# A change to a kernel

A Trainium2 kernel in Tile for eight cores. Each change is traced through the code before it is run; then its result is given, and at the end why.

## The inputs

From the reference program:

~~~python
kernel_name = 'mk_adj_preln_d2_adj_r2_659172'
_drawn_inputs = setup_float32
def setup_float32(seed: int=0):
    np.random.seed(seed)
    _w = jnp.asarray
    def _rec_inputs():
        import jax
        import jax.numpy as jnp
        _gk = jax.random.key(0)
        x = -0.0005207 + 1.001 * jax.random.normal(jax.random.fold_in(_gk, 1), (8192, 128), jnp.float32)
        _a = jax.random.bernoulli(jax.random.fold_in(_gk, 2), 0.00195312, (8192, 8192))
        _a = jnp.logical_or(_a, jnp.swapaxes(_a, -1, -2))
        _a = jnp.logical_or(_a, jnp.eye(8192, dtype=bool))
        _af = _a.astype(jnp.float32)
        adj = _af
        return (x, adj)
    x, adj = _rec_inputs()
    def _L0_gnn_setup():
        import jax, jax.numpy as jnp
        import numpy as np
        N = 4096
        D = 128
        ALPHA = 0.2
        NEG_INF = -9000000000000000.0
        key = jax.random.key(0)
        k1, k2, k3, k4, k5, k6 = jax.random.split(key, 6)
        inputs = jax.random.normal(k1, (N, D), dtype=jnp.float32)
        adj = (jax.random.uniform(k2, (N, N)) < 32.0 / N).astype(jnp.float32)
        adj = jnp.maximum(adj, jnp.eye(N, dtype=jnp.float32))
        cmt_weight = jax.random.uniform(k3, (N, 1), dtype=jnp.float32)
        W = jax.random.normal(k4, (D, D), dtype=jnp.float32) * (1.0 / np.sqrt(D))
        a1 = jax.random.normal(k5, (D, 1), dtype=jnp.float32) * 0.1
        a2 = jax.random.normal(k6, (D, 1), dtype=jnp.float32) * 0.1
        return {'inputs': inputs, 'adj': adj, 'cmt_weight': cmt_weight, 'W': W, 'a1': a1, 'a2': a2}
    _L0_gnn_all = _L0_gnn_setup()
    _L0_gnn_in = {k: v for k, v in _L0_gnn_all.items() if k in ('cmt_weight', 'W', 'a1', 'a2')}
    del _L0_gnn_all
    def _L1_gnn_setup():
        import jax, jax.numpy as jnp
        import numpy as np
        N = 10000
        D = 128
        F = 128
        K = F // 8
        key = jax.random.key(0)
        k1, k2, k3, k4, k5 = jax.random.split(key, 5)
        h = jax.random.normal(k1, (N, D), dtype=jnp.float32)
        adj = jax.random.uniform(k2, (N, N), dtype=jnp.float32)
        W1 = jax.random.normal(k3, (D, K), dtype=jnp.float32) * 0.05
        W2 = jax.random.normal(k4, (K, D, F), dtype=jnp.float32) * 0.05
        b = jax.random.normal(k5, (K, F), dtype=jnp.float32) * 0.05
        return {'h': h, 'adj': adj, 'W1': W1, 'W2': W2, 'b': b}
    _L1_gnn_all = _L1_gnn_setup()
    _L1_gnn_in = {k: v for k, v in _L1_gnn_all.items() if k in ('W1', 'W2', 'b')}
    del _L1_gnn_all
    return {'x': x, 'adj': adj, 'L0_gnn_cmt_weight': _L0_gnn_in['cmt_weight'], 'L0_gnn_W': _L0_gnn_in['W'], 'L0_gnn_a1': _L0_gnn_in['a1'], 'L0_gnn_a2': _L0_gnn_in['a2'], 'L1_gnn_W1': _L1_gnn_in['W1'], 'L1_gnn_W2': _L1_gnn_in['W2'], 'L1_gnn_b': _L1_gnn_in['b']}
def setup_float32(seed=0):
    import zlib
    import numpy as np
    out = dict(_drawn_inputs(seed))
    spreads = {}
    factors = {'L0_gnn_a1': 6.427, 'L1_gnn_b': 6.357}
    for name, (base, spread) in spreads.items():
        noise = np.random.default_rng([zlib.crc32(name.encode()), seed]).standard_normal(out[name].shape)
        drawn = base * np.exp(spread * noise) if base else spread * noise
        out[name] = jnp.asarray(drawn.astype(out[name].dtype))
    for name, factor in factors.items():
        out[name] = (out[name] * factor).astype(out[name].dtype)
    return out
def setup_inputs():
    return {k: jnp.asarray(v).astype(jnp.bfloat16) for k, v in setup_float32(0).items()}
~~~

## The kernel

This version passes the check below.

~~~python
from contextlib import ExitStack
from concourse import mybir
from concourse.masks import make_identity
BF = mybir.dt.bfloat16
F32 = mybir.dt.float32
A = mybir.AluOpType
AF = mybir.ActivationFunctionType
GROUPS = [list(range(8))]
R = 1024
D = 128
K = 16
NA = 6
NB = 2
WA = NA * 128
WB = NB * 128
EPS = 1e-5
TINY = 1e-32
SHIFT = 24.0
BIG = 2.0 ** 126
def input_shard_spec():
    rows = ("core_a", "core_b", "hbm")
    return {"x": (rows, None), "adj": (rows, None)}
def kernel(tc, ins, outs):
    nc = tc.nc
    x, adj, out = ins["x"], ins["adj"], outs[0]
    W, a1, a2 = ins["L0_gnn_W"], ins["L0_gnn_a1"], ins["L0_gnn_a2"]
    W1, W2, b = ins["L1_gnn_W1"], ins["L1_gnn_W2"], ins["L1_gnn_b"]
    unitsA = [(r, (th * 4 + j, th * 4 + j + 1), 0, WA) for th in range(2) for r in range(8) for j in (0, 2)]
    unitsB = [(r, tuple(range(4 * th, 4 * th + 4)), WA, WB) for th in range(2) for r in range(8)]
    units = unitsA + unitsB
    NUA, NU = len(unitsA), len(units)
    with ExitStack() as st:
        st.enter_context(tc.manual_schedule())
        cp = st.enter_context(tc.sbuf_pool(name="const", bufs=1))
        wp = st.enter_context(tc.sbuf_pool(name="work", bufs=2))
        natp = st.enter_context(tc.sbuf_pool(name="nat", bufs=1))
        adjp = st.enter_context(tc.sbuf_pool(name="adjt", bufs=1))
        ep = st.enter_context(tc.sbuf_pool(name="ew", bufs=1))
        tp_ = st.enter_context(tc.psum_pool(name="tps", bufs=1))
        accp = st.enter_context(tc.psum_pool(name="accps", bufs=1))
        NNAT = 9
        NQ = 64
        qorder = [q for q in range(NQ) if q < 32 or q % 4 != 3] + [q for q in range(32, NQ) if q % 4 == 3]
        qpos = {q: i for i, q in enumerate(qorder)}
        nat = {}
        def load(q):
            th, r, Tq = q // 32, (q // 4) % 8, q % 4
            t = natp.tile([128, 2, 512], BF, name=f"nat{q}", offset=(qpos[q] % NNAT) * 2048)
            j0 = r * R + th * 512
            nc.sync.dma_start(out=t[:], in_=adj[Tq * 256:(Tq + 1) * 256, j0:j0 + 512].rearrange("(p s) j -> p s j", s=2))
            nat[q] = t
        xs = cp.tile([128, 8, D], BF, name="xs", tag="xs")
        xr = x[:, :].rearrange("(T p s) d -> p T s d", p=128, s=2)
        Wext = cp.tile([128, 128], BF, name="Wext")
        for g in range(2):
            if g == 1:
                nc.sync.dma_start(out=Wext[:], in_=W[:, :])
            nc.sync.dma_start(out=xs[:, 4 * g:4 * g + 4, :].rearrange("p (T s) d -> p T s d", s=2), in_=xr[:, 2 * g:2 * g + 2])
        a12 = cp.tile([128, 2], BF, name="a12")
        nc.scalar.dma_start(out=a12[:, 1:2], in_=a2[:, :])
        nc.scalar.dma_start(out=a12[:, 0:1], in_=a1[:, :])
        nc.scalar.preload_act_table_set("natural_log_exp_and_others")
        for q in qorder[:NNAT]:
            load(q)
        ident = cp.tile([128, 128], BF, name="ident")
        make_identity(nc, ident[:])
        W1s = cp.tile([128, K], BF, name="W1s")
        W2s = cp.tile([128, K, 128], BF, name="W2s")
        bs = cp.tile([K, 128], BF, name="bs")
        def late_loads():
            nc.sync.dma_start(out=W1s[:], in_=W1[:, :])
            nc.sync.dma_start(out=W2s[:], in_=W2[:, :, :].rearrange("k c f -> c k f"))
            nc.sync.dma_start(out=bs[:], in_=b[:, :])
        eps_t = cp.tile([128, 1], F32, name="eps_t")
        nc.vector.memset(eps_t[:], EPS)
        sh_t = cp.tile([128, 1], F32, name="sh_t")
        nc.vector.memset(sh_t[:], -SHIFT)
        tiny = cp.tile([128, 128], BF, name="tiny")
        nc.vector.memset(tiny[:], TINY)
        mine = cp.tile([128, 9, 130], BF, name="mine", tag="m1")
        nc.vector.memset(mine[:, 8, 128:130], 8.0)
        Wp = cp.tile([128, 8, 9, 130], BF, name="Wp", tag="gather")
        c1 = tc.collective(replica_groups=GROUPS, shared_outs=[Wp[:]], sems=2)
        cc1 = c1.__enter__()
        adjT = {}
        msk = {}
        Pt = {}
        pT = {}
        rings = [0]
        def ring():
            rings[0] += 1
            return (rings[0] - 1) % 4
        def T_pe(q, tag):
            th, r, Tq = q // 32, (q // 4) % 8, q % 4
            if Tq == 0:
                adjT[r, th] = adjp.tile([128, 4, R], BF, name=f"aT{q}")
            ps = tp_.tile([128, 4, 256], BF, name="pT", tag=tag)
            for j in range(4):
                for i in range(2):
                    c = (j // 2) * 256 + j % 2
                    nc.tensor.transpose(ps[:, j, i * 128:(i + 1) * 128], nat[q][:, i, c:c + 255:2], ident[:])
            pT[q] = ps
        def T_evac(q, evac=nc.scalar.copy):
            th, r, Tq = q // 32, (q // 4) % 8, q % 4
            evac(adjT[r, th][:, :, Tq * 256:(Tq + 1) * 256], pT[q][:])
        def T(q, evac=nc.scalar.copy):
            T_pe(q, f"t{ring()}")
            T_evac(q, evac)
            if qpos[q] + NNAT < NQ:
                load(qorder[qpos[q] + NNAT])
        def aT(r, jt, lo, hi):
            return adjT[r, jt // 4][:, jt % 4, lo:hi]
        def unit_view(t, u):
            r, jts, lo, w = units[u]
            return t[:, 0:len(jts) * w].rearrange("p (a b) -> p a b", b=w)
        def mask_src(u):
            r, jts, lo, w = units[u]
            return adjT[r, jts[0] // 4][:, jts[0] % 4:jts[0] % 4 + len(jts), lo:lo + w]
        POFF, MOFF, USZ = 0, 4 * 3072, 3072
        def u_ts(u, n, slot):
            r, jts, lo, w = units[u]
            if n == 0:
                Pt[u] = ep.tile([128, 1536], BF, name=f"P{u}", offset=POFF + slot * USZ)
            nc.vector.tensor_scalar(Pt[u][:, n * w:(n + 1) * w], Rb[:, lo:lo + w], Wp[:, r, jts[n], 129:130], None, op0=A.max)
        def u_mask(u, act, slot):
            msk[u] = ep.tile([128, 1536], BF, name=f"msk{u}", offset=MOFF + slot * USZ)
            if act:
                nc.scalar.activation(unit_view(msk[u], u), mask_src(u), AF.Relu, scale=BIG)
            else:
                nc.vector.tensor_scalar(unit_view(msk[u], u), mask_src(u), 0.0, None, op0=A.is_gt)
        def u_tt(u, act, pool):
            r, jts, lo, w = units[u]
            nw = len(jts) * w
            (nc.gpsimd if pool else nc.vector).tensor_tensor(Pt[u][:, 0:nw], Pt[u][:, 0:nw], msk[u][:, 0:nw], op=A.min if act else A.mult)
        accA = [accp.tile([128, 3, 129], F32, name=f"acc0_{g}", tag=f"a{g}") for g in range(2)]
        accB = accp.tile([128, 2, 129], F32, name="acc0_2", tag="b")
        def acc0(ib):
            return accA[ib // 3][:, ib % 3, :] if ib < NA else accB[:, ib - NA, :]
        started = set()
        def MM(u):
            r, jts, lo, w = units[u]
            for n, jt in enumerate(jts):
                for i in range(w // 128):
                    ib = lo // 128 + i
                    bank = ib // 3
                    nc.tensor.matmul(acc0(ib), Pt[u][:, n * w + i * 128:n * w + (i + 1) * 128], Wp[:, r, jt, 0:129],
                                     start=bank not in started, stop=False, skip_group_check=True)
                    started.add(bank)
        hno = iter((0, 1))
        def ln_stats(src, nt):
            stats = wp.tile([128, nt, 6], F32, name="stats", tag="st")
            mv = wp.tile([128, nt, 2], F32, name="mv", tag="mv")
            rstd = wp.tile([128, nt], F32, name="rstd", tag="rs")
            for t in range(nt):
                nc.vector.bn_stats(stats[:, t, :], src(t))
            for t in range(nt):
                nc.vector.bn_aggr(mv[:, t, :], stats[:, t, :])
            return mv, rstd
        def ln_rstd(mv, rstd):
            nc.scalar.activation(rstd[:], mv[:, :, 1], AF.Ln, bias=eps_t[:, 0:1])
            nc.scalar.activation(rstd[:], rstd[:], AF.Exp, scale=-0.5)
        def ln_norm(src, nt, mv, rstd):
            if nt == 4:
                hn = ep.tile([128, nt, D], BF, name="hn", offset=MOFF + USZ + next(hno) * 1024)
            else:
                hn = wp.tile([128, nt, D], BF, name="hn", tag="hn")
            for t in range(nt):
                nc.vector.tensor_scalar(hn[:, t, :], src(t), mv[:, t, 0:1], rstd[:, t:t + 1], op0=A.subtract, op1=A.mult)
            return hn
        def ln_T(hn, nt, dst):
            ps = tp_.tile([128, nt * 128], BF, name="ph", tag=f"t{ring()}")
            for t in range(nt):
                nc.tensor.transpose(ps[:, t * 128:(t + 1) * 128], hn[:, t, :], ident[:])
            nc.scalar.activation(dst, ps[:], AF.Relu)
        hT = ep.tile([128, R], BF, name="hT", offset=MOFF + 2 * USZ)
        vq = cp.tile([128, 8], F32, name="vq")
        def proj(g):
            ps = tp_.tile([128, 4, 128], F32, name="pwh", tag=f"t{ring()}")
            pf = tp_.tile([128, 4], F32, name="pf", tag=f"t{ring()}")
            for t in range(4):
                nc.tensor.matmul(pf[:, t:t + 1], hT[:, (4 * g + t) * 128:(4 * g + t + 1) * 128], w2c[:], start=(t == 0), stop=(t == 3), skip_group_check=True)
            for t in range(4):
                nc.tensor.matmul(ps[:, t, :], hT[:, (4 * g + t) * 128:(4 * g + t + 1) * 128], Wext[:], start=(t == 0), stop=(t == 3), skip_group_check=True)
            nc.scalar.activation(vq[:, 4 * g:4 * g + 4], pf[:], AF.Exp, scale=0.2)
            nc.scalar.activation(mine[:, 4 * g:4 * g + 4, 129:130].rearrange("p a b -> p (a b)"), pf[:], AF.Exp, scale=0.8, bias=sh_t[:, 0:1])
            nc.vector.tensor_tensor(mine[:, 4 * g:4 * g + 4, 0:128], ps[:], vq[:, 4 * g:4 * g + 4].unsqueeze(2).to_broadcast([128, 4, 128]), op=A.mult)
            nc.vector.tensor_copy(mine[:, 4 * g:4 * g + 4, 128:129].rearrange("p a b -> p (a b)"), vq[:, 4 * g:4 * g + 4])
        def bcast(cc, sem, dst, src):
            return cc.remote_dma_broadcast_einops(dst, src, remote_sem=sem, repeat="R p t f -> S p R t f")
        s0 = lambda t: xs[:, t, :]
        s1 = lambda t: xs[:, 4 + t, :]
        mv0, rs0 = ln_stats(s0, 4)
        ln_rstd(mv0, rs0)
        mv1, rs1 = ln_stats(s1, 4)
        ln_rstd(mv1, rs1)
        psw = tp_.tile([128, 128], BF, name="psw", tag=f"t{ring()}")
        nc.tensor.transpose(psw[:], Wext[:], ident[:])
        WT = cp.tile([128, 128], BF, name="WT")
        nc.vector.tensor_copy(WT[:], psw[:])
        T(0)
        hn0 = ln_norm(s0, 4, mv0, rs0)
        psa = tp_.tile([128, 2], F32, name="psa", tag=f"t{ring()}")
        nc.tensor.matmul(psa[:], WT[:], a12[:], start=True, stop=True)
        ln_T(hn0, 4, hT[:, 0:512])
        w2c = cp.tile([128, 1], BF, name="w2c")
        nc.vector.tensor_copy(w2c[:], psa[:, 1:2])
        hn1 = ln_norm(s1, 4, mv1, rs1)
        w1bc = cp.tile([128, 128], BF, name="w1bc")
        nc.vector.tensor_copy(w1bc[:], psa[:, 0:1].to_broadcast([128, 128]))
        proj(0)
        inc0 = bcast(cc1, cc1.sems[0], Wp[:, :, 0:4, :], mine[:, 0:4, :])
        ln_T(hn1, 4, hT[:, 512:1024])
        T(1, nc.vector.tensor_copy)
        proj(1)
        T(2)
        pse = tp_.tile([128, 128], F32, name="pse", tag=f"t{ring()}")
        for t in range(8):
            nc.tensor.matmul(pse[:], hT[:, t * 128:(t + 1) * 128], Wext[:], start=(t == 0), stop=(t == 7))
        nc.vector.tensor_copy(mine[:, 8, 0:128], pse[:])
        inc1 = bcast(cc1, cc1.sems[1], Wp[:, :, 4:9, :], mine[:, 4:9, :])
        Rb = cp.tile([128, R], BF, name="Rb")
        for g in range(2):
            ps = tp_.tile([128, 512], F32, name="pr", tag=f"t{ring()}")
            nc.tensor.matmul(ps[:], w1bc[:], hT[:, g * 512:(g + 1) * 512], start=True, stop=True)
            nc.scalar.activation(Rb[:, g * 512:(g + 1) * 512], ps[:], AF.Exp, scale=-0.8, bias=sh_t[:, 0:1])
            nc.vector.tensor_scalar(Rb[:, g * 512:(g + 1) * 512], Rb[:, g * 512:(g + 1) * 512], 1.0, None, op0=A.min)
        cc1.wait_inc(cc1.sems[0], inc0, acquire=[Wp[:, :, 0:4, :]])
        cc1.wait_inc(cc1.sems[1], inc1, acquire=[Wp[:, :, 4:9, :]])
        esum = cp.tile([128, 129], BF, name="esum")
        x1 = None
        nodeT, h2T, px, Gs, sends, rec, lnst, hns, tmp, mxs = {}, {}, {}, {}, {}, {}, {}, {}, {}, {}
        KK = K // 2
        state = {}
        acc1 = []
        ops = []
        class Op:
            def __init__(self, eng, dur, prio, fn, deps=(), acq=None, reads=(), lat=None):
                self.eng, self.dur, self.prio, self.fn, self.acq, self.reads = eng, dur, prio, fn, acq, reads
                self.deps = [d for d in deps if d is not None]
                self.lat = {"PE": 0.25, "ACT": 0.17, "DVE": 0.14, "POOL": 0.16, "NET": 0.0, "SP": 2.1}[eng] if lat is None else lat
                self.start = self.end = self.slot = None
                self.left = 0
                for o in reads:
                    o.left += 1
                ops.append(self)
        def schedule(free_at, slots):
            free = dict(free_at)
            pool = {c: [(0.0, i) for i in range(n)] for c, n in slots.items()}
            todo = list(ops)
            order = []
            while todo:
                best = {}
                for o in todo:
                    if any(d.end is None for d in o.deps) or (o.acq and not pool[o.acq]):
                        continue
                    t = max([free[o.eng]] + [d.end + (d.lat if d.eng != o.eng else 0.0) for d in o.deps])
                    if o.acq:
                        t = max(t, min(pool[o.acq])[0])
                    k = best.get(o.eng)
                    if k is None:
                        best[o.eng] = [t, [(t, o)]]
                    else:
                        k[0] = min(k[0], t)
                        k[1].append((t, o))
                eng, (t0, cand) = min(best.items(), key=lambda e: e[1][0])
                t, o = min((c for c in cand if c[0] <= t0 + 0.02), key=lambda c: -c[1].prio)
                o.start, o.end = t, t + o.dur
                if o.acq:
                    e = min(pool[o.acq])
                    pool[o.acq].remove(e)
                    o.slot = e[1]
                free[eng] = o.end
                for w in o.reads:
                    w.left -= 1
                    w.last = max(getattr(w, "last", 0.0), o.end + o.lat)
                    if w.left == 0:
                        pool[w.acq].append((w.last, w.slot))
                order.append(o)
                todo.remove(o)
            return sorted(order, key=lambda o: o.start)
        evac_op = {}
        loads = {}
        for i, q in enumerate(qorder):
            if i < 3:
                evac_op[q] = None
                continue
            if i >= NNAT + 3:
                loads[q] = Op("SP", 0.79, 900 - i, lambda q=q: load(q), deps=[loads["pe", qorder[i - NNAT]]])
            t = Op("PE", 0.57, 600 - i, None, deps=[loads.get(q)], acq="t")
            loads["pe", q] = t
            t.fn = lambda q=q, t=t: T_pe(q, f"t{t.slot}")
            evac_op[q] = Op("ACT", 0.93, 600 - i, lambda q=q: T_evac(q), deps=[t], reads=[t])
        lateW = Op("SP", 3.0, 0, late_loads, deps=[loads[qorder[-1]]])
        Wdep = {}
        for th, t in ((0, 14.5), (1, 18.5)):
            Wdep[th] = Op("NET", 0.0, 0, lambda: None)
            Wdep[th].end = t
            ops.remove(Wdep[th])
        mmA, mmB, uop = [], [], {}
        for u, (r, jts, lo, w) in enumerate(units):
            isA = u < NUA
            n = u if isA else u - NUA
            th = jts[0] // 4
            g4 = 4 * (th * 8 + r)
            src = [evac_op[g4 + i] for i in ((0, 1, 2) if isA else (3,))]
            pool = (n % 2 == 1 and n < NUA - 3) if isA else (n % 2 == 1 and n < 14)
            act = not pool and (not isA or n >= 28)
            if pool and isA:
                lastpool = u
            pr = 900 - n if isA else 500 - n
            gate = [] if isA else [mmA[-4]]
            t1 = Op("DVE", 0.36 if isA else 0.22, pr, None, deps=[Wdep[th]] + gate, acq="P")
            t1.fn = lambda u=u, t=t1: u_ts(u, 0, t.slot)
            ts = [t1] + [Op("DVE", 0.36 if isA else 0.22, pr, lambda u=u, i=i: u_ts(u, i, None), deps=[t1]) for i in range(1, len(jts))]
            nw = len(jts) * w
            m = Op("ACT" if act else "DVE", 0.1 + nw * 0.00083 if act else 0.09 + nw * 0.00026, pr, None, deps=src + [t1], acq="m")
            m.fn = lambda u=u, m=m, a=act: u_mask(u, a, m.slot)
            t = uop[u] = Op("POOL" if pool else "DVE", nw * 0.00203 if pool else 0.1 + nw * 0.00053, pr, lambda u=u, a=act, p=pool: u_tt(u, a, p), deps=ts + [m], reads=[m])
            mm = Op("PE", 0.07 * nw / 128, pr, lambda u=u: MM(u), deps=[t], reads=[t1])
            (mmA if isA else mmB).append(mm)
        def f_esum():
            ps = tp_.tile([128, 129], F32, name="pes", tag=f"t{es.slot}")
            for r in range(8):
                nc.tensor.matmul(ps[:], ident[:], Wp[:, r, 8, 0:129], start=(r == 0), stop=(r == 7))
            state["pes"] = ps
        es = Op("PE", 0.57, 610, f_esum, deps=[mmA[20]], acq="t")
        es2 = Op("ACT", 0.25, 1000, lambda: nc.scalar.copy(esum[:], state["pes"][:]), deps=[es], reads=[es])
        def f_cx():
            c1.__exit__(None, None, None)
            state["Xp"] = [natp.tile([128, 8, 2, 128], BF, name=f"Xp{g}", offset=4096 * g) for g in range(4)]
            state["cx"] = tc.collective(replica_groups=GROUPS, shared_outs=[t[:] for t in state["Xp"]], sems=4)
            state["cc"] = state["cx"].__enter__()
        cxop = Op("POOL", 0.5, 2000, f_cx, deps=[loads["pe", qorder[-1]], uop[lastpool]])
        xalloc = []
        def f_tiny(ts):
            def f():
                for ib in ts:
                    nc.tensor.matmul(acc0(ib), tiny[:], esum[:], start=False, stop=True, skip_group_check=True)
                if not xalloc:
                    xalloc.append(cp.tile([128, 8, D], F32, name="x1", tag="m1"))
            return f
        def warm(n, prio, deps, tag):
            def f():
                wt = accp.tile([128, 512], F32, name="warm", tag=tag)
                for _ in range(n):
                    nc.tensor.matmul(wt[:], ident[:], Rb[:, 0:512], start=True, stop=True)
            return Op("PE", 0.28 * n, prio, f, deps=deps)
        tinyA = Op("PE", 0.42, 1000, f_tiny(range(6)), deps=mmA + [es2])
        tinyB = Op("PE", 0.14, 1000, f_tiny(range(6, 8)), deps=mmB + [es2])
        arrive, l1ops, node_op = {}, [], {}
        relu_op = {}
        pxe = {}
        def xv(g):
            return xalloc[0][:, 2 * g:2 * g + 2, :]
        def build_chain(g):
            pr = 1000 + 10 * (3 - g)
            ts = (2 * g, 2 * g + 1)
            tiny_op = tinyA if g < 3 else tinyB
            def f_recip():
                rec[g] = wp.tile([128, 2], F32, name="rec", tag="rec")
                for n, ib in enumerate(ts):
                    nc.vector.reciprocal(rec[g][:, n:n + 1], acc0(ib)[:, 128:129])
            def f_relu():
                for n, ib in enumerate(ts):
                    nc.scalar.activation(xalloc[0][:, ib, :], acc0(ib)[:, 0:128], AF.Relu, scale=rec[g][:, n:n + 1])
            def f_add():
                nc.vector.tensor_tensor(xv(g), xv(g), xs[:, 2 * g:2 * g + 2, :], op=A.add)
            def f_stats():
                lnst[g] = ln_stats(lambda t: xalloc[0][:, 2 * g + t, :], 2)
            def f_norm():
                hns[g] = ln_norm(lambda t: xalloc[0][:, 2 * g + t, :], 2, *lnst[g])
            def f_T():
                tmp[g] = tp_.tile([128, 256], BF, name="ph", tag=f"t{oT.slot}")
                for t in range(2):
                    nc.tensor.transpose(tmp[g][:, t * 128:(t + 1) * 128], hns[g][:, t, :], ident[:])
            def f_h2():
                h2T[g] = cp.tile([128, 256], BF, name=f"h2T{g}")
                nc.scalar.activation(h2T[g][:], tmp[g][:], AF.Relu)
            def f_node():
                state["pn", g] = tp_.tile([K, 256], F32, name="pn", tag=f"t{on.slot}")
                nc.tensor.matmul(state["pn", g][:], W1s[:], h2T[g][:], start=True, stop=True)
            def f_nodecp():
                nT = cp.tile([K, 256], BF, name=f"nodeT{g}")
                nc.scalar.copy(nT[:], state["pn", g][:])
                nodeT[ts[0]], nodeT[ts[1]] = nT[:, 0:128], nT[:, 128:256]
            o1 = Op("DVE", 0.16, pr, f_recip, deps=[tiny_op])
            relu_op[g] = Op("ACT", 0.52, pr, f_relu, deps=[o1])
            o2 = Op("DVE", 0.36, pr, f_add, deps=[relu_op[g]])
            o3 = Op("DVE", 0.72, pr, f_stats, deps=[o2])
            o4 = Op("ACT", 0.45, pr, lambda: ln_rstd(*lnst[g]), deps=[o3])
            o5 = Op("DVE", 0.54, pr, f_norm, deps=[o4])
            oT = Op("PE", 0.2, pr, f_T, deps=[o5], acq="t")
            oh = Op("ACT", 0.28, pr, f_h2, deps=[oT], reads=[oT])
            on = Op("PE", 0.14, pr - 5, f_node, deps=[oh, lateW], acq="t")
            oc = Op("ACT", 0.28, pr - 50, f_nodecp, deps=[on], reads=[on])
            node_op[g] = oc
            if g < 3:
                pxo = Op("PE", 0.0, pr, lambda: None, deps=[oh, cxop] + ([pxe[0]] if g == 2 else []), acq="t" if g == 1 else None, lat=0.0)
            else:
                pxo = Op("PE", 0.0, pr, lambda: None, deps=[oh, relu_op[3]], lat=0.0)
            def px_tile():
                if g == 1:
                    return tp_.tile([128, 2, 128], F32, name="px1", tag=f"t{pxo.slot}")
                return accp.tile([128, 2, 128], F32, name=f"px{g}", tag="b" if g == 3 else "d")
            bcs, cps, gms = [], [], []
            for k2 in range(KK):
                def f_bc(k2=k2):
                    pb = tp_.tile([128, 2, 256], F32, name="pb", tag=f"t{bcs[k2].slot}")
                    for i in range(2):
                        k = 2 * k2 + i
                        nc.tensor.matmul(pb[:, i, :], W1s[:, k:k + 1].to_broadcast([128, 128]), h2T[g][:], start=(i == 0), stop=(i == 1), skip_group_check=True)
                    state["pb", g, k2] = pb
                def f_cp(k2=k2):
                    sl = cps[k2].slot
                    if sl == 0:
                        G = natp.tile([128, 2, 256], BF, name=f"G{g}{k2}", offset=17408)
                    else:
                        G = wp.tile([128, 2, 256], BF, name=f"G{g}{k2}", tag=f"G{sl}", bufs=1)
                    nc.scalar.copy(G[:], state["pb", g, k2][:])
                    Gs[g, k2] = G
                def f_mul(k2=k2):
                    nc.vector.tensor_tensor(Gs[g, k2][:], Gs[g, k2][:], h2T[g][:].unsqueeze(1).to_broadcast([128, 2, 256]), op=A.mult)
                def f_gm(k2=k2):
                    if k2 == 0:
                        px[g] = px_tile()
                    for i in range(2):
                        k = 2 * k2 + i
                        for t in range(2):
                            nc.tensor.matmul(px[g][:, t, :], Gs[g, k2][:, i, t * 128:(t + 1) * 128], W2s[:, k, :],
                                             start=(k == 0 and t == 0), stop=(k == K - 1), skip_group_check=True)
                b_ = Op("PE", 0.28, pr - 1, f_bc, deps=[oh, lateW, cxop], acq="t")
                c_ = Op("ACT", 0.5, pr - 1, f_cp, deps=[b_, cxop], acq="G", reads=[b_])
                m_ = Op("DVE", 0.35, pr - 1, f_mul, deps=[c_])
                g_ = Op("PE", 0.29, pr, f_gm, deps=[m_, pxo] + gms[-1:], reads=[c_])
                bcs.append(b_)
                cps.append(c_)
                gms.append(g_)
            def f_mx():
                mxs[g] = natp.tile([128, 2, 128], BF, name=f"mx{g}", offset=16384 + g % 2 * 512)
                nc.scalar.copy(mxs[g][:], px[g][:])
            pxe[g] = Op("ACT", 0.28, pr, f_mx, deps=gms, reads=[pxo] if g == 1 else [])
            def f_send():
                sends[g] = bcast(state["cc"], state["cc"].sems[g], state["Xp"][g][:], mxs[g][:])
            sd = Op("POOL", 0.1, 1500, f_send, deps=[pxe[g], cxop])
            arrive[g] = Op("NET", 5.5, 0, lambda: state["cc"].wait_inc(state["cc"].sems[g], sends[g], acquire=[state["Xp"][g][:]]), deps=[sd])
        def l1(g, ib, r):
            if not acc1:
                acc1.extend(accp.tile([128, 4, 128], F32, name=f"acc1_{i}", tag=f"a{i}") for i in range(2))
            for i in range(2):
                bank = ("L1", ib // 4)
                nc.tensor.matmul(acc1[ib // 4][:, ib % 4, :], aT(r, 2 * g + i, ib * 128, (ib + 1) * 128), state["Xp"][g][:, r, i, :],
                                 start=bank not in started, stop=False, skip_group_check=True)
                started.add(bank)
        warm(6, 990, [tinyA], "d")
        for g in range(4):
            build_chain(g)
        for g in range(3):
            for ib in range(8):
                for hf in range(2):
                    def f(g=g, ib=ib, hf=hf):
                        for r in range(4 * hf, 4 * hf + 4):
                            l1(g, ib, r)
                    Op("PE", 0.57, 100 - 10 * g - ib, f, deps=[arrive[g], relu_op[2]])
        for o in schedule({"PE": 12.0, "ACT": 12.5, "DVE": 13.2, "POOL": 12.0, "NET": 0.0, "SP": 18.0}, {"t": 4, "P": 4, "m": 3, "G": 3}):
            o.fn()
        x1 = xalloc[0]; print("SIM", "T63", loads["pe", 63].start, "mm", [round(m.start,1) for m in mmA[::4]], "tinyA", tinyA.start, "arr", [arrive[g].start for g in range(4)], "tinyB", tinyB.start, "end", max(o.end for o in ops))
        state["cx"].__exit__(None, None, None)
        og = cp.tile([128, 8, 8, D], BF, name="og", tag="gather")
        c2 = tc.collective(replica_groups=GROUPS, shared_outs=[og[:]], sems=4)
        cc2 = c2.__enter__()
        mo = cp.tile([128, 8, D], BF, name="mo", tag="xs")
        for pc in range(4):
            for ib in (2 * pc, 2 * pc + 1):
                nc.tensor.matmul(acc1[ib // 4][:, ib % 4, :], nodeT[ib], bs[:], start=False, stop=False, skip_group_check=True)
                for r in range(8):
                    l1(3, ib, r)
            lo = (2 * pc) % 4
            nc.vector.scalar_tensor_tensor(mo[:, 2 * pc:2 * pc + 2, :], acc1[pc // 2][:, lo:lo + 2, :], 0.0, x1[:, 2 * pc:2 * pc + 2, :], op0=A.max, op1=A.add)
            inc = bcast(cc2, cc2.sems[pc], og[:, :, 2 * pc:2 * pc + 2, :], mo[:, 2 * pc:2 * pc + 2, :])
            cc2.wait_inc(cc2.sems[pc], inc, acquire=[og[:, :, 2 * pc:2 * pc + 2, :]])
        c2.__exit__(None, None, None)
        for pc in range(4):
            o = out[:, :].rearrange("(r T p s) d -> T p r (s d)", r=8, p=128, s=2)[pc]
            for g, eng in enumerate((nc.sync, nc.scalar)):
                eng.dma_start(out=o[:, 4 * g:4 * g + 4, :], in_=og[:, 4 * g:4 * g + 4, 2 * pc:2 * pc + 2, :].rearrange("p r s d -> p r (s d)"))
~~~

## The check

Each version is built for the chip and then run in the instruction-level simulator with its race detector on. The run must end, and the outputs must be finite and agree with the reference within bounds. A version can fail by a data race, a semaphore race, a deadlock, NaN or inf, wrong values, a read of memory that it has not written, or a refusal by the build. The simulator fills memory that was never written with NaN and refuses most reads of bytes that still belong to an earlier tile. Tile gives a tile its slot at its first write; tiles of one tag take their slots in the order in which the code first writes them, while other ready work may be reordered; a deadlock over slots is found when the kernel is built.

## Change 1, to the kernel above

~~~diff
--- before.py
+++ after.py
@@ -1,5 +1,5 @@
 from contextlib import ExitStack
-from concourse import mybir
+from concourse import bass, mybir
 from concourse.masks import make_identity
 BF = mybir.dt.bfloat16
 F32 = mybir.dt.float32
@@ -36,6 +36,7 @@
         natp = st.enter_context(tc.sbuf_pool(name="nat", bufs=1))
         adjp = st.enter_context(tc.sbuf_pool(name="adjt", bufs=1))
         ep = st.enter_context(tc.sbuf_pool(name="ew", bufs=1))
+        drp = st.enter_context(tc.tile_pool(name="dram", bufs=1, space=bass.MemoryType.DRAM))
         tp_ = st.enter_context(tc.psum_pool(name="tps", bufs=1))
         accp = st.enter_context(tc.psum_pool(name="accps", bufs=1))
         NNAT = 9
@@ -120,10 +121,10 @@
         def u_ts(u, n, slot):
             r, jts, lo, w = units[u]
             if n == 0:
-                Pt[u] = ep.tile([128, 1536], BF, name=f"P{u}", offset=POFF + slot * USZ)
+                Pt[u] = ep.tile([128, 1536 if u < NUA else 1024], BF, name=f"P{u}", offset=POFF + slot * USZ)
             nc.vector.tensor_scalar(Pt[u][:, n * w:(n + 1) * w], Rb[:, lo:lo + w], Wp[:, r, jts[n], 129:130], None, op0=A.max)
         def u_mask(u, act, slot):
-            msk[u] = ep.tile([128, 1536], BF, name=f"msk{u}", offset=MOFF + slot * USZ)
+            msk[u] = ep.tile([128, 1536 if u < NUA else 1024], BF, name=f"msk{u}", offset=MOFF + slot * USZ)
             if act:
                 nc.scalar.activation(unit_view(msk[u], u), mask_src(u), AF.Relu, scale=BIG)
             else:
@@ -380,7 +381,7 @@
                 state["pn", g] = tp_.tile([K, 256], F32, name="pn", tag=f"t{on.slot}")
                 nc.tensor.matmul(state["pn", g][:], W1s[:], h2T[g][:], start=True, stop=True)
             def f_nodecp():
-                nT = cp.tile([K, 256], BF, name=f"nodeT{g}")
+                nT = state["nT", g] = cp.tile([K, 256], BF, name=f"nodeT{g}")
                 nc.scalar.copy(nT[:], state["pn", g][:])
                 nodeT[ts[0]], nodeT[ts[1]] = nT[:, 0:128], nT[:, 128:256]
             o1 = Op("DVE", 0.16, pr, f_recip, deps=[tiny_op])
@@ -392,7 +393,7 @@
             oT = Op("PE", 0.2, pr, f_T, deps=[o5], acq="t")
             oh = Op("ACT", 0.28, pr, f_h2, deps=[oT], reads=[oT])
             on = Op("PE", 0.14, pr - 5, f_node, deps=[oh, lateW], acq="t")
-            oc = Op("ACT", 0.28, pr - 50, f_nodecp, deps=[on], reads=[on])
+            oc = Op("ACT", 0.28, pr - 5, f_nodecp, deps=[on], reads=[on])
             node_op[g] = oc
             if g < 3:
                 pxo = Op("PE", 0.0, pr, lambda: None, deps=[oh, cxop] + ([pxe[0]] if g == 2 else []), acq="t" if g == 1 else None, lat=0.0)
@@ -403,6 +404,11 @@
                     return tp_.tile([128, 2, 128], F32, name="px1", tag=f"t{pxo.slot}")
                 return accp.tile([128, 2, 128], F32, name=f"px{g}", tag="b" if g == 3 else "d")
             bcs, cps, gms = [], [], []
+            def f_store():
+                state["nd", g] = drp.tile([K, 256], BF, name=f"nd{g}")
+                nc.sync.dma_start(out=state["nd", g][:], in_=state["nT", g][:])
+            if g > 0:
+                os_ = Op("SP", 0.6, 2000, f_store, deps=[oc])
             for k2 in range(KK):
                 def f_bc(k2=k2):
                     pb = tp_.tile([128, 2, 256], F32, name="pb", tag=f"t{bcs[k2].slot}")
@@ -428,6 +434,19 @@
                         for t in range(2):
                             nc.tensor.matmul(px[g][:, t, :], Gs[g, k2][:, i, t * 128:(t + 1) * 128], W2s[:, k, :],
                                              start=(k == 0 and t == 0), stop=(k == K - 1), skip_group_check=True)
+                def f_ld(k2=k2):
+                    sl = cps[k2].slot
+                    G = ep.tile([128, 2, 256], BF, name=f"G{g}{k2}", offset=(POFF if sl < 4 else MOFF - 4 * USZ) + sl * USZ + 2048)
+                    nd = state["nd", g][2 * k2:2 * k2 + 2, :].rearrange("k n -> (k n)").unsqueeze(0).to_broadcast([128, 512])
+                    nc.sync.dma_start(out=G[:].rearrange("p k n -> p (k n)"), in_=nd)
+                    Gs[g, k2] = G
+                if g > 0:
+                    c_ = Op("SP", 0.6, 2000 - k2, f_ld, deps=[os_, cxop], acq="N")
+                    m_ = Op("DVE", 0.35, pr - 1, f_mul, deps=[c_])
+                    g_ = Op("PE", 0.29, pr, f_gm, deps=[m_, pxo, lateW] + gms[-1:], reads=[c_])
+                    cps.append(c_)
+                    gms.append(g_)
+                    continue
                 b_ = Op("PE", 0.28, pr - 1, f_bc, deps=[oh, lateW, cxop], acq="t")
                 c_ = Op("ACT", 0.5, pr - 1, f_cp, deps=[b_, cxop], acq="G", reads=[b_])
                 m_ = Op("DVE", 0.35, pr - 1, f_mul, deps=[c_])
@@ -461,7 +480,7 @@
                         for r in range(4 * hf, 4 * hf + 4):
                             l1(g, ib, r)
                     Op("PE", 0.57, 100 - 10 * g - ib, f, deps=[arrive[g], relu_op[2]])
-        for o in schedule({"PE": 12.0, "ACT": 12.5, "DVE": 13.2, "POOL": 12.0, "NET": 0.0, "SP": 18.0}, {"t": 4, "P": 4, "m": 3, "G": 3}):
+        for o in schedule({"PE": 12.0, "ACT": 12.5, "DVE": 13.2, "POOL": 12.0, "NET": 0.0, "SP": 18.0}, {"t": 4, "P": 4, "m": 3, "G": 3, "N": 7}):
             o.fn()
         x1 = xalloc[0]; print("SIM", "T63", loads["pe", 63].start, "mm", [round(m.start,1) for m in mmA[::4]], "tinyA", tinyA.start, "arr", [arrive[g].start for g in range(4)], "tinyB", tinyB.start, "end", max(o.end for o in ops))
         state["cx"].__exit__(None, None, None)
~~~

### Trace

1. The diff, hunk by hunk.
- The import adds `bass`.
- A DRAM pool `drp` is added with `bufs=1`.
- `Pt[u]` and `msk[u]` shrink from 1536 to 1024 elements for units with `u >= NUA`.
- `f_nodecp` also stores its tile under `state["nT", g]`.
- `oc` rises in priority from `pr - 50` to `pr - 5`.
- For g > 0, `f_store` writes `nT` to DRAM tile `nd{g}` on the sync queue, through new op `os_`.
- For g > 0, `f_ld` loads two rows of `nd`, broadcast to 128 partitions, into a G tile in pool `ep`; the broadcast matmul and ACT copy are skipped.
- A slot class `"N": 7` is added.

2. Smaller P and mask tiles. A B unit has four `jts` and w = 256, so `u_ts` writes columns 0:256 up to 768:1024, and `unit_view` takes `0:len(jts)*w` = 0:1024. `u_tt` and `MM` stop at 1024 as well. An A unit has two `jts` and w = 768, hence 1536, unchanged. B tiles take 2048 bytes and A tiles 3072. No index passes the new end.

3. Where G lands. `[128, 2, 256]` bf16 is 1024 bytes per partition. For sl = 0 the offset is 0 + 0 + 2048, giving 2048..3072. For sl = 3 it is 9216 + 2048 = 11264..12288. For sl = 4 the base is `MOFF - 4 * USZ` = 0, giving 12288 + 2048 = 14336..15360. For sl = 6 it is 18432 + 2048 = 20480..21504. These are the last 1024 bytes of the four P and three mask slots, and 21504 is the old end of `ep`. B tiles use the first 2048 bytes of each slot. `hn` occupies 15360..17408, while sl = 5 starts at 17408. `hT` occupies 18432..20480, and sl = 6 starts at 20480. All are disjoint.

4. Can an A tile still own the last 1024 bytes? G's load depends on `os_`, which follows `oc`, `on`, `oh`, and so on back to `tiny_op`. For g = 1, 2 that is `tinyA`, with `deps=mmA + [es2]`. For g = 3 it is `tinyB`, with `deps=mmB + [es2]`; every B unit has `gate = [mmA[-4]]`, which alone does not cover the last three A units. Does chain 3 get ahead of them? Its recip `o1` needs only `tinyB`. But `mmB` entries also sit on PE with priority 500 − n, against 900 − n for A, and the four P slots pass through A units first. More firmly, `relu_op[3]` uses `xalloc`, and chain 3 runs through LN, transpose, node, store and load, many microseconds after 16 B units; three A units of higher priority cannot remain behind that. Even in that order, the slot counters of P and N would place an A tile over a G tile if an A unit's first `u_ts` came after a G load, which the 14.5 and 18.5 µs gates and these priorities likely exclude.

5. Release of the old tiles. The load's first write claims bytes of a 3072-byte A tile whose last reader is `MM` on PE, emitted earlier; Tile's dependency wait orders the DMA after it. A later B tile claims the other 2048 bytes. Splitting an old tile among several new ones leaves both parts with writers of their own, so nothing reads stale bytes.

6. DRAM round trip. `f_store` writes `nd` [16, 256], and `f_ld` reads `[2*k2:2*k2+2, :]`: rows 0:2 for k2 = 0, 6:8 for k2 = 3, 14:16 for k2 = 7, covering all 16. Both go on the sync queue. The Trainium skill's DMA page says two DMAs on one queue are not ordered, and that the completion semaphore is what orders them. The model omits `lat` within one engine, so the load is emitted directly behind the store. `nd` is a pool tile, however, so Tile tracks its read-after-write and places the semaphore wait. Only time is lost.

7. Legality of the load. Two contiguous rows merge to 512 elements, and the step-0 partition dimension is on the source. The same DMA page allows a repeated source. The destination's dim 0 is 128 partitions with a contiguous 1024-byte run. There is no cast and no PSUM operand. `nT` is SBUF, written by `nc.scalar.copy` before the store.

8. Values. Before, G[p, i, n] was the sum over c of W1s[c, k] h2T[c, n], in fp32, rounded to bf16. Now it is `nodeT[k, n]`, the same contraction with the same rounding. The flattened order (k n) matches `[2, 256]` in G. `f_mul` and `f_gm` then index `i` as before. No value changes beyond summation details.

9. Waits dropped with `b_`. The removed op carried `oh`, `lateW` and `cxop`. `c_` keeps `cxop`, `g_` gains `lateW` for `W2s`, and `os_` reaches `oh` and `lateW` through `on`. `cps` and `gms` are still appended, so `cps[k2].slot` is set before `f_ld` runs, and `gms[-1:]` keeps the accumulation order, with start on k = 0.

10. Can the seven N slots stall? Eight loads per chain, 24 in all. Chain 1 may hold k2 = 0..6, with k2 = 7 losing to chain 2's k2 = 0 at priority 2000. Chain 2's `gm` ops need `pxe[0]`, and chain 0 uses class G, not N. Chain 3 needs `relu_op[3]`, also free of N. `px1` needs one "t" slot, which the fewer `bcs` leave easier to get. Each chain's held slots drain without another chain's N slot. On SP, a later claimant starts after the reader's end, so the emitted order has no backward wait.

11. Names and tags. `G{g}{k2}` in `ep` has g > 0 only; natp and the wp tags keep g = 0. `nd1..nd3` are separate names, as `h2T{g}` are. `px0` and `px2` share "d" with the `pxe[0]` dependency intact.

12. Forecast. No fault follows from the printed lines. The riskiest access is the broadcast read of `nd` right behind its store; it closes through Tile's tracking of the `drp` tile. Next is G over old A bytes, closed by `deps=mmA + [es2]` for chains 1 and 2 and by order for chain 3. Some doubt stays on mixing the DRAM pool with this mode. A pass is expected.

Verdict before the run: it passes the check (chance of passing: 77 in 100).

### Result

The version passed the check.

## Why change 1 passed

A near version deadlocked:

~~~text
concourse.bass_interp.DeadlockException: Deadlock detected!
Tile P40_1937 (needed by I-1938, InstTensorScalarPtr from kernel.py::125) is waiting for a slot of tag 'offset=3072 bytes=3072 bufs=1 align_bytes=32' of pool 'ew' (bufs=1); live tiles on the bytes of that tag's free slots: G11_1907.
Tile G12_1917 (needed by I-1918, InstDMACopy from kernel.py::441) is waiting for a slot of tag 'offset=8192 bytes=1024 bufs=1 align_bytes=32' of pool 'ew' (bufs=1); live tiles on the bytes of that tag's free slots: P38_1843.
If tiles on the same bytes must be live at the same time, give one of them other bytes, for example with offset= or a larger ring window.
[cut]
~~~

From that version to this one:

~~~diff
--- before.py
+++ after.py
@@ -122,8 +122,8 @@
             r, jts, lo, w = units[u]
             if n == 0:
-                Pt[u] = ep.tile([128, 1536], BF, name=f"P{u}", offset=POFF + slot * USZ)
+                Pt[u] = ep.tile([128, 1536 if u < NUA else 1024], BF, name=f"P{u}", offset=POFF + slot * USZ)
             nc.vector.tensor_scalar(Pt[u][:, n * w:(n + 1) * w], Rb[:, lo:lo + w], Wp[:, r, jts[n], 129:130], None, op0=A.max)
         def u_mask(u, act, slot):
-            msk[u] = ep.tile([128, 1536], BF, name=f"msk{u}", offset=MOFF + slot * USZ)
+            msk[u] = ep.tile([128, 1536 if u < NUA else 1024], BF, name=f"msk{u}", offset=MOFF + slot * USZ)
             if act:
                 nc.scalar.activation(unit_view(msk[u], u), mask_src(u), AF.Relu, scale=BIG)
~~~

The place most likely to break is the last 1024 bytes of the P and mask slots, where `f_ld` now puts G while B units still run. `schedule` hands out "P", "m" and "N" as separate classes and knows nothing of shared bytes. What keeps it right is `1536 if u < NUA else 1024`: NUA is 32, so units 32 to 47 take 2048 bytes, and G starts at `sl * USZ + 2048`. In P slot 1 a B tile holds 3072..5120 and G holds 5120..6144, which do not meet.

In the near version the B tiles still took 3072 bytes. The message shows both directions: P40, a B unit, wants 3072..6144 while G11 lives there, and G12 wants 8192..9216 while P38 holds 6144..9216. P38's release needs its `MM` on PE, and G11's needs its `f_mul` and `f_gm`. Likely those sit behind the waiting instructions in queue order; the message does not name that part of the cycle.

The deciding rule comes from the message: tiles live at the same time must have different bytes. A tiles keep 3072 bytes. For chains 1 and 2 `tinyA`, with `deps=mmA + [es2]`, puts every A unit's matmul ahead of G.

On a chip. No chip run of this version is shown, and a pass in the simulator leaves that open.

The trace in hindsight. The forecast was right. Step 3 decided it: B tiles use the first 2048 bytes of each slot and G the rest. Step 12 nevertheless ranked the `nd` read as riskiest, while the near version's failure was in those slot bytes.

Step 5 is false for slots 4 to 6: it says "a 3072-byte A tile whose last reader is `MM`", but a mask tile is last read by `u_tt`, on DVE or Pool.

Step 4 rested on a guess for chain 3: "three A units of higher priority cannot remain behind that" is argued from priorities, since `tinyB` does not list `mmA`. The 14.5 and 18.5 µs gates that the step also cites set only an earliest start, so they cannot rule out a late A unit. The pass settles that the emitted order builds, and settles the doubt about a DRAM pool in this mode.

To carry over. When a hand-made schedule hands out tiles from separate slot classes at fixed offsets in one pool, compare the allocated byte ranges, not only the written ones, of every pair that can be live together. A shared range can close a slot cycle that the schedule's own model cannot see.
